# A change to a kernel

A Trainium2 kernel in raw Bass. Each change is traced through the code before it is run; then its result is given, and at the end why.

## The inputs

From the reference program:

~~~python
kernel_name = 'mk_gnn_ffn_d1_gnn_r8_32ab7c'
~~~

The reference program's inputs, by name, type and shape:

~~~text
x: float32 [12500, 256]
src: int32 [212500]
dst: int32 [212500]
L0_gnn_W_layer: float32 [256, 256]
L0_gnn_b_layer: float32 [256]
L0_gnn_w_a1: float32 [1, 256]
L0_gnn_b_a1: float32 [1]
L0_gnn_w_a2: float32 [1, 256]
L0_gnn_b_a2: float32 [1]
L0_ffn_W_gat: float32 [256, 16]
L0_ffn_att_src: float32 [4, 4]
L0_ffn_att_dst: float32 [4, 4]
L0_ffn_b_gat: float32 [16]
L0_ffn_ln_gamma: float32 [16]
L0_ffn_ln_beta: float32 [16]
L0_ffn_W1: float32 [4, 256, 512]
L0_ffn_b1: float32 [4, 512]
L0_ffn_W2: float32 [4, 512, 256]
L0_ffn_b2: float32 [4, 256]
L0_ffn_edge_index: int32 [2, 131072]
~~~

## The kernel

This version passes the check below. Parts that the changes do not touch are left out, as marked.

~~~python
from contextlib import ExitStack, contextmanager
import numpy as np
import concourse.bass as bass
from concourse import mybir
FP32 = mybir.dt.float32
I32 = mybir.dt.int32
BF16 = mybir.dt.bfloat16
ALU = mybir.AluOpType
ACT = mybir.ActivationFunctionType
AX = mybir.AxisListType
P = 128
NODES = 12500
D = 256
TILES = -(-NODES // P)
PADDED = TILES * P
LAST = NODES - (TILES - 1) * P
W = 2048
# ... lines 18 to 20 left out
HE = HEADS * EXPERTS
# ... lines 22 to 25 left out
LOW = (1 << 14) - 1
PAD_ROW = PADDED - 1
GW_IN = 24
# ... lines 29 to 34 left out
        self.cols = 16 * -(-self.tiles // 16)
# ... lines 36 to 38 left out
GNN = Graph(212500)
GATE_EDGES = 131072
GATE_TILES = -(-(GATE_EDGES + NODES) // P)
GC = 66
GATE_CHUNKS = GATE_TILES // GC
assert GATE_CHUNKS * GC == GATE_TILES
BATCH = 6
BATCHES = GC // BATCH
CH = 20
# ... lines 48 to 56 left out
HALF = W // 2
SEVEN = 7
X_RING = 6
MIX_RING = 9
# ... lines 61 to 67 stand in the diff
POINTS = len(SORT_AT)
class Tally:
    def __init__(self, sem, start=0):
        self.sem, self.base, self.local = sem, start, 0
        self.made = 0
    def add(self, ins, k=1):
        ins.then_inc(self.sem, k)
        return self.pass_by(k)
    def pass_by(self, k=1):
        self.local += k
        self.made += k
        return self.n
    @property
    def n(self):
        return self.base + self.local
# ... lines 83 to 108 left out
def sort_asks():
    at, n = [], 59
# ... lines 111 to 134 left out
LATE = -(-MIX_FROM // EXPERTS)
# ... lines 136 to 150 left out
def program(nc, a, out, consts):
    ctx = ExitStack()
    with ctx:
        def sb(name, shape, dt=FP32):
            return ctx.enter_context(nc.sbuf_tensor(name, shape, dt))
        def sem(name):
            return ctx.enter_context(nc.semaphore(name))
        def dram(name, shape, dt=FP32):
            return nc.dram_tensor(name, shape, dt, kind="Internal").ap()
        h_table = dram("h_table", (2 * PADDED, ROW))
        step_blocks = dram("step_blocks", (GNN.q // P, P), I32)
        x1_rows = dram("x1_rows", (TILES // SEVEN, P, SEVEN * D))
        xT_tiles = dram("xT_tiles", (TILES // SEVEN, P, SEVEN * D))
        gate_table = dram("gate_table", (PADDED, GW_IN))
        y_rows = dram("y_rows", (GROUPS, P, EXPERTS * 2 * D))
        MEM = sb("MEM", [P, 30720 + 17552])
        R1, WK = MEM[:, 0:30720], MEM[:, 30720:]
        FK = sb("FK", [P, 1280])
        FI = sb("FI", [P, 1280])
        sort_bufs = [WK[:, 1920 + i * W:1920 + (i + 1) * W] for i in range(2)]
        spare = WK[:, 6016:7040]
        XR = R1[:, 0:TILES * D].rearrange("p (t d) -> p t d", d=D)
        ACC = R1[:, 0:TILES * ROW].rearrange("p (t d) -> p t d", d=ROW)
# ... lines 174 to 180 stand in the diff
        ident, iota_row = sb("ident", [P, P]), sb("iota_row", [P, P])
        signs, part_id = sb("signs", [P, 8]), sb("part_id", [P, 1])
        stat = sb("stat", [P, TILES, 2])
        rstd, shift = sb("rstd", [P, TILES]), sb("shift", [P, TILES])
# ... lines 185 to 192 left out
        block_row = sb("block_row", [1, 2, C], I32)
# ... lines 194 to 196 left out
        ps = ctx.enter_context(nc.psum_tensor("ps", [P, 8 * 512], FP32))
# ... lines 198 to 214 left out
        filled, keys_in = sem("filled"), sem("keys_in")
        dve_done, to_turn, turned = sem("dve_done"), sem("to_turn"), sem("turned")
# ... lines 217 to 219 left out
        xn_ready, xn_turned, xT_ready = sem("xn_ready"), sem("xn_turned"), sem("xT_ready")
        lin_ready, lin_copied = sem("lin_ready"), sem("lin_copied")
        rows_out = [sem(f"rows_out{s}") for s in range(2)]
        idx_ready, gate_idx_ready = sem("idx_ready"), sem("gate_idx_ready")
# ... lines 224 to 229 stand in the diff
        resets_turned, resets_kept = sem("resets_turned"), sem("resets_kept")
        lasts_ready, lasts_turned, chain_ready = sem("lasts_ready"), sem("lasts_turned"), sem("chain_ready")
        chain_turned, falls_ready, weights_turned = sem("chain_turned"), sem("falls_ready"), sem("weights_turned")
        apart, edge_rows, ones_set = sem("apart"), sem("edge_rows"), sem("ones_set")
# ... lines 234 to 269 left out
        NP2 = TILES // 2
# ... lines 271 to 288 left out
        early_idx = WK[:, 5504:5504 + GATE_TILES]
# ... lines 290 to 302 left out
        GACC = R1[0:3 * CH, take(PADDED + P)]
# ... lines 304 to 347 left out
        def _(sp):
# ... lines 349 to 351 left out
            sp.wait_ge(filled, 4)
            def load_keys(rows, cols, parts):
                n = rows.shape[0] // parts
                r, c = (sort_bufs[i].bitcast(I32) for i in range(2))
                sp.dma_start(r[0:parts, 0:n], rows.rearrange("(p c) -> p c", p=parts)).then_inc(keys_in, 16)
                sp.dma_start(c[0:parts, 0:n], cols.rearrange("(p c) -> p c", p=parts)).then_inc(keys_in, 16)
                sp.dma_start(r[0:HEADER_PARTS, n:n + HEADERS], consts["headers"]).then_inc(keys_in, 16)
            load_keys(a["src"], a["dst"], HEADER_PARTS)
            sp.dma_start(w_nat, a["W_layer"].rearrange("(k p) d -> p k d", p=P)).then_inc(w_in, 16)
            for i, name in enumerate(("w_a2", "w_a1")):
                sp.dma_start(wa[:, :, i], a[name][0, :].rearrange("(k p) -> p k", p=P),
                         allow_slow_non_contiguous=True).then_inc(w_in, 16)
            sp.dma_start(bcol[:, :, 0], a["b_layer"].rearrange("(k p) -> p k", p=P),
                         allow_slow_non_contiguous=True).then_inc(w_in, 16)
# ... lines 366 to 373 left out
            def rows(table, width, base, pair):
                for s in range(2):
                    sp.wait_ge(lin_copied, base + pair * 2 + s + 1)
                    sp.dma_start(table[bass.ds((pair * 2 + s) * P, P), :], lin[s][:, 0:width]).then_inc(rows_out[s], 16)
                    if table is h_table:
                        sp.dma_start(table[bass.ds((pair * 2 + s) * P + PADDED, P), :],
# ... lines 380 to 399 stand in the diff
            def load_x(g):
                s = g % X_RING
                if g >= X_RING:
                    sp.wait_ge(x1_out[s], 16 * (g // X_RING))
# ... lines 404 to 431 left out
            sp.dma_start(b1_cols[:, :], a["b1"].rearrange("e f -> (e f)").rearrange("(c p) -> p c", p=P),
                         allow_slow_non_contiguous=True).then_inc(weights_in, 16)
# ... lines 434 to 490 left out
        def _(pool):
            r, c = (sort_bufs[i].bitcast(I32) for i in range(2))
            pool.memset(r, PAD_ROW).then_inc(filled, 1)
            pool.memset(c, 0).then_inc(filled, 1)
            pool.memset(XR[:, TILES - 1, :], 0.0).then_inc(filled, 2)
            pool.wait_ge(w_in, 16 * 7)
            pool.tensor_copy(bcol[:, :, 1:3], bcol[:, :, 0:1].broadcast_to([P, 2, 2])).then_inc(bias_spread, 1)
            for s in range(2):
                pool.wait_ge(rows_out[s], 32 * NP2)
            pool.wait_ge(idx_ready, 1)
            for c in range(CHUNKS):
                if c == 2:
# ... lines 503 to 513 stand in the diff
                                            bass.IndirectOffsetOnAxis(ap=GI.bitcast(I32)[:, q:q + 1], axis=0)
                                            ).then_inc(rows_landed[c % 2], 16)
            pool.wait_ge(xT7_out[0], 16 * 4)
            pool.wait_ge(gate_idx_ready, 1)
            pool.wait_ge(table_out, 16 * SEVENS)
            for c in range(GATE_CHUNKS):
                if c >= GATE_RING:
                    pool.wait_ge(parts_ready, c - GATE_RING + 1)
                for j in range(GC):
                    q = c * GC + j
                    pool.indirect_dma_start(GR[:, c % GATE_RING, j, :], None, gate_table,
                                            bass.IndirectOffsetOnAxis(ap=FI.bitcast(I32)[:, q:q + 1], axis=0)
                                            ).then_inc(gate_landed[c % GATE_RING], 16)
            for i, g in enumerate(finish_order()):
                rows, signal = (x1in[g % MIX_RING], fin_out[g % MIX_RING]) if g < LATE else (x1_late[g - LATE], late_out)
                pool.wait_ge(fin_ready, 2 * (i + 1))
                if g < GROUPS - 1:
                    pool.dma_start(out[2 * g * P:2 * (g + 1) * P, :].rearrange("(t p) d -> p t d", p=P), rows).then_inc(signal, 16)
                else:
                    pool.dma_start(out[(TILES - 2) * P:(TILES - 1) * P, :], rows[:, 0, :]).then_inc(signal, 16)
                    pool.dma_start(out[(TILES - 1) * P:, :], rows[0:LAST, 1, :]).then_inc(signal, 16)
# ... lines 535 to 538 left out
        def _(act):
            for k in range(4):
                act.wait_ge(prep_turned, 4)
                act.copy(proj[:, k % 2, (k // 2) * P:(k // 2 + 1) * P], ps[:, 2048 + k * P:2048 + (k + 1) * P]).then_inc(prep_copied, 1)
            act.wait_ge(prep_turned, 5)
            for kd in range(2):
                act.copy(proj[:, kd, D:D + 2], ps[:, 2560 + 2 * kd:2562 + 2 * kd]).then_inc(prep_copied, 1)
            act.copy(bias_row[:, D:D + 2], ps[0:3, 3072:3074]).then_inc(prep_copied, 1)
# ... lines 547 to 556 left out
            def keep_xT(t, s, first=False):
# ... lines 558 to 560 left out
                act.copy(xT[s], psT[s]).then_inc(xT_ready, 1)
            def keep_lin(t, s, i=None):
# ... lines 563 to 565 left out
                act.copy(lin[s], psL[s]).then_inc(lin_copied, 1)
# ... lines 567 to 569 left out
            with act.Fori(1, NP2 - 1) as i:
                for s in range(2):
                    norm_x(2 * i + 2 + s, s)
                    keep_xT(2 * i + 1 + s, 1 - s)
                    keep_lin(2 * i + s, s, i)
# ... lines 575 to 581 stand in the diff
                c, j = divmod(q, C)
                if j == 0:
                    act.wait_ge(edge_rows, c + 1)
                if q >= HOTS:
                    act.wait_ge(summed, q - HOTS + 1)
                act.activation(hot[:, q % HOTS, :], iota_row[:, :], ACT.Abs,
                               bias=neg_rows[:, c % 2, j:j + 1]).then_inc(apart, 1)
            act.wait_ge(marks_made, 1)
# ... lines 590 to 592 left out
            for c in range(CHUNKS):
                p = c % 2
                act.wait_ge(scores_turned, c + 1)
                act.activation(rings[p][:, :, D], ones_col.broadcast_to([P, C]), ACT.Identity).then_inc(ones_set, 1)
# ... lines 597 to 599 left out
                act.copy(weights[:, p, 0, :], ps_weights[:, 0:C]).then_inc(weights_kept, 1)
# ... lines 601 to 615 left out
            for g in range(SEVENS + 3):
                if g < SEVENS:
                    part = slice(g * SEVEN, (g + 1) * SEVEN)
                    act.wait_ge(moments_ready, g + 1)
                    act.activation(rstd[:, part], stat[:, part, 1], ACT.Sqrt, bias=eps[:, :]).then_inc(deviations, 1)
                if 2 <= g < SEVENS + 2:
                    for b in range(4):
                        part = slice(512 * b, min(512 * b + 512, SEVEN * D))
                        act.wait_ge(norm_turned, 4 * (g - 2) + b + 1)
                        act.copy(turned7[g - 2][:, part], ps[:, part]).then_inc(xT7_ready, 1)
# ... lines 626 to 631 left out
                if g >= 3:
                    act.wait_ge(table_summed, g - 2)
                    act.copy(table7[g - 3], ps7[(g - 3) % 2]).then_inc(table_ready, 1)
# ... lines 635 to 643 left out
            def gate_step(c, k):
                if k == 1:
                    act.wait_ge(edge_scores_turned, c + 1)
                    act.copy(gVM[:, 0, :, 1:P + 1], ps_src).then_inc(sources_kept, 1)
                if k == 4:
# ... lines 649 to 651 left out
                    act.copy(GR[:, c % GATE_RING, :, HE:CH], ps_shares.rearrange("p h t -> p t h")).then_inc(shares_kept, 1)
                if 5 <= k < 5 + BATCHES:
                    plain_hots(c, k - 5)
            def plain_hots(c, b):
                made = c * BATCHES + b
                at = c * GC + b * BATCH
# ... lines 658 to 660 left out
                for j in range(BATCH):
                    act.activation(off_rows[:, j, :], iota_row[:, :], ACT.Abs, scale=-1.0,
                                   bias=rel[:, at + j:at + j + 1]).then_inc(off_made, 1)
# ... lines 664 to 679 left out
        def _(dve):
            done, ask = Tally(dve_done), Tally(to_turn)
            def link(ins, tally=None):
                tally = tally or done
                dve.wait_ge(tally.sem, tally.add(ins))
            back = Tally(turned)
            def answer(n=1):
                dve.wait_ge(turned, back.pass_by(n))
            dve.memset(eps[:, :], EPS).then_inc(dve_done, 1)
            dve.memset(ones_row[:, :], 1.0).then_inc(dve_done, 1)
# ... lines 690 to 705 left out
            def scales(part, signal):
                link(dve.reciprocal(rstd[:, part], rstd[:, part]))
                dve.scalar_tensor_tensor(shift[:, part], stat[:, part, 0], -1.0, rstd[:, part], ALU.mult, ALU.mult).then_inc(signal, 1)
            def node_statistics():
# ... lines 710 to 716 left out
                dve.wait_ge(dve_done, done.n)
                statistics(bn)
                dve.engine_nop().then_inc(stat_ready, 1)
# ... lines 720 to 733 left out
            def sort_units(g, after_seven=None):
# ... lines 735 to 751 left out
                def directed_stage(j, k):
# ... lines 753 to 755 left out
                    for d in range(2):
# ... lines 757 to 759 left out
                        if d:
                            dve.wait_ge(dve_done, done.n)
# ... lines 762 to 776 left out
                for k in range(12, 19):
# ... lines 778 to 791 left out
                    for mm in range(m - 1, -1, -1):
                        yield from stage(mm, None if mm else ask)
                    answer(2)
                    o = sort_bufs[1 - cur[0]]
# ... lines 796 to 798 left out
                    yield
                    link(dve.tensor_tensor(o[:, 1024:2048], ps[:, 0:1024], spare, ALU.max))
                    cur[0] = 1 - cur[0]
                    yield
# ... lines 803 to 841 stand in the diff
                yield
                link(dve.tensor_scalar(e2, e0, 0, None, ALU.is_equal))
                yield
                link(dve.tensor_scalar(e1, e1, 1 + own, None, ALU.add))
                yield
                link(dve.tensor_tensor(e1, e1, e2, ALU.mult))
                yield
# ... lines 849 to 879 stand in the diff
                dve.wait_ge(keys_in, 80)
                link(dve.tensor_scalar(c, c, 1, None, ALU.add))
                yield
                link(dve.tensor_scalar(r, r, 14, TAG, ALU.logical_shift_left, ALU.bitwise_or))
                yield
                link(dve.tensor_tensor(r, r, c, ALU.bitwise_or))
                yield
                def both(width):
                    return sort_bufs[cur[0]][:, 0:width], sort_bufs[1 - cur[0]][:, 0:width]
                def stage(j, width, tally=None):
                    (lo, hi), (olo, ohi) = (halves(v, j) for v in both(width))
                    done.add(dve.tensor_tensor(olo, lo, hi, ALU.min))
                    if width == W:
# ... lines 893 to 896 left out
                def directed_stage(j, k):
# ... lines 898 to 903 left out
                    dve.wait_ge(dve_done, done.n)
                    cur[0] = 1 - cur[0]
                    yield
                def flip(i, tally=None):
                    old, new = both(HALF)
# ... lines 909 to 911 left out
                def cross(m, width, tally):
                    half = width // 2
                    for h in range(2):
                        answer()
                        part = slice(h * half, (h + 1) * half)
# ... lines 917 to 931 left out
                for m in range(7):
# ... lines 933 to 938 left out
                    new = both(HALF)[1]
# ... lines 940 to 947 left out
                old, new = both(W)
# ... lines 949 to 963 left out
                new = both(W)[1].rearrange("p (h b n) -> p h b n", h=2, b=2)
                link(dve.tensor_copy(sv, turned_keys[:, :, 1, :]))
                yield
                done.add(dve.tensor_tensor(new[:, :, 0, :], turned_keys[:, :, 0, :], sv, ALU.min))
                yield
                link(dve.tensor_tensor(new[:, :, 1, :], turned_keys[:, :, 0, :], sv, ALU.max))
                cur[0] = 1 - cur[0]
                yield
                for j in range(8, -1, -1):
                    yield from stage(j, W, None if j else ask)
                answer(2)
                n = (GATE_TILES - HALF + 7) // 8
                done.add(dve.tensor_copy(FK[:, 0:HALF].rearrange("p (q c) -> p c q", c=8),
                                         ps[:, 0:HALF].rearrange("p (c q) -> p c q", c=8)))
# ... lines 978 to 984 stand in the diff
                for w in range(2):
                    link(dve.tensor_tensor(att_prod[:, :, :], gate_w[:, :, 0:HE], att[:, w:w + 1, :].broadcast_to([P, 2, HE]), ALU.mult))
                    link(dve.tensor_reduce(gate_w[:, :, HE + 4 * w:HE + 4 * w + 4],
                                           att_prod[:, :, :].rearrange("p k (h e) -> p k h e", e=EXPERTS), AX.X, ALU.add))
                dve.engine_nop().then_inc(gate_w_ready, 1)
                yield
            units = gate_units()
            def marks(c):
                dve.wait_ge(marks_turned, c + 1)
                done.add(dve.tensor_scalar(brought[:, 2:3], ps_marks[:, 0:1], -1.0, None, ALU.add))
                link(dve.tensor_scalar(EB[:, 1:P + 1], ps_marks, 0.5, BIG, ALU.subtract, ALU.mult), taken)
                dve.tensor_tensor_scan(FSB[:, 1:P + 1], EB[:, 1:P + 1], EB[:, 1:P + 1], BIG, ALU.min,
                                       ALU.min).then_inc(firsts_ready, 1)
            def weights_of(c):
# ... lines 999 to 1015 left out
                dve.wait_ge(dve_done, done.n)
# ... lines 1017 to 1029 left out
                dve.tensor_scalar(MF[:, edges], iota_row[0:C, :], brought[:, 2:3], fall, ALU.is_equal,
                                  ALU.mult).then_inc(falls_ready, 1)
            def add_chunk(c):
# ... lines 1033 to 1035 left out
                for first, n in ((0, 15), (15, C - 15)):
                    _, blocks = nc.values_load_multi_w_load_instructions(
                        block_row[0:1, p, first:first + n],
                        engines=[mybir.EngineType.DVE], min_val=0, max_val=TILES - 1,
                        skip_runtime_bounds_check_because="the blocks are masked and clamped to 0..TILES - 1")
                    for j in range(first, first + n):
                        q = c * C + j
                        if j in SORT_AT:
                            next(units, None)
                        dve.wait_ge(summed, q + 1)
                        target = R1[:, bass.ds(blocks[j - first] * ROW, ROW)]
# ... lines 1047 to 1052 stand in the diff
            marks(0)
            for c in range(CHUNKS):
                weights_of(c)
                add_chunk(c)
                if c < CHUNKS - 1:
                    marks(c + 1)
            for _ in units:
                pass
            dve.wait_ge(added, GNN.steps)
            link(dve.tensor_scalar(rden, ACC[:, :, D], 1e-30, None, ALU.max))
            link(dve.reciprocal(rden, rden))
            def residual(g):
# ... lines 1065 to 1072 left out
                dve.wait_ge(dve_done, done.n)
# ... lines 1074 to 1076 left out
                dve.wait_ge(dve_done, done.n)
                statistics(bn1, slice(SEVEN * g, SEVEN * g + SEVEN))
                dve.engine_nop().then_inc(moments_ready, 1)
# ... lines 1080 to 1082 left out
            for g in range(SEVENS):
                residual(g)
                if g == 0:
                    dve.tensor_copy(FI[:, 0:GATE_TILES].bitcast(I32), early_idx.bitcast(I32)).then_inc(gate_idx_ready, 1)
# ... lines 1087 to 1089 left out
            keys, tmp = FK.bitcast(I32)[:, 0:GATE_TILES], WK[:, 14336:14336 + GATE_TILES].bitcast(I32)
# ... lines 1091 to 1106 left out
            dve.engine_nop().then_inc(flags_taken, 1)
            dve.wait_ge(weights_in, 16 * 5)
            def y_copy(n):
# ... lines 1110 to 1112 left out
                dve.tensor_tensor(ystage[:, n % 4],
                                  ps[:, 2048 + n % 2 * 512:2560 + n % 2 * 512].rearrange("p (t d) -> p t d", t=2),
                                  b2_all[:, n % 4:n % 4 + 1, :].broadcast_to([P, 2, D]), ALU.add).then_inc(y_copied, 1)
            def columns(c, first, n):
                _, at = nc.values_load_multi_w_load_instructions(
# ... lines 1118 to 1120 left out
            def gate_step(c, k):
# ... lines 1122 to 1126 left out
                if k == 0:
# ... lines 1128 to 1136 left out
                    dve.wait_ge(dve_done, done.n)
# ... lines 1138 to 1197 left out
                if 6 <= k < 6 + BATCHES:
                    b = k - 6
                    first = c * GC + b * BATCH
                    at = columns(c, b * BATCH, BATCH)
# ... lines 1202 to 1267 left out
            def mix(g):
# ... lines 1269 to 1271 left out
                for e in range(EXPERTS):
                    for z in range(2):
                        if e:
                            dve.wait_ge(dve_done, before[z])
# ... lines 1276 to 1283 left out
            def late_mix(n):
                g, e = divmod(n, EXPERTS)
                rows = x1_late[g - LATE]
# ... lines 1287 to 1289 left out
                for z in range(2):
                    if e:
                        dve.wait_ge(dve_done, last_of[z])
                    at = 2048 + n % 2 * 512 + z * D
# ... lines 1294 to 1299 left out
                dve.wait_ge(dve_done, done.n)
                if e == EXPERTS - 1:
                    dve.wait_ge(fin_ready, fins.n)
                dve.engine_nop().then_inc(y_copied, 1)
# ... lines 1304 to 1320 left out
        def _(pe):
            asked = Tally(to_turn)
            def asked_for():
                pe.wait_ge(to_turn, asked.pass_by())
            pe.wait_ge(consts_in, 64)
            pe.wait_ge(w_in, 16 * 7)
            pe.wait_ge(dve_done, 3)
            for k in range(4):
                kd, kn = k % 2, k // 2
                pe.transpose(ps[:, 2048 + k * P:2048 + (k + 1) * P], w_nat[:, kn, kd * P:(kd + 1) * P],
                             ident[:, :]).then_inc(prep_turned, 1)
# ... lines 1332 to 1336 left out
            for kn in range(2):
                ins = pe.matmul(ps[0:3, 3072:3074], bcol[:, kn, :], wa[:, kn, :], start=kn == 0, stop=kn == 1)
            ins.then_inc(prep_turned, 1)
            pe.wait_ge(proj_ready, 1)
            def turn_x(t, s, first=False):
                pe.wait_ge(xn_ready, t + 1)
                if not first:
                    pe.wait_ge(xT_ready, t - 1)
                for k in range(2):
                    ins = pe.transpose(psT[s][:, k * P:(k + 1) * P], xn[s][:, k * P:(k + 1) * P], ident[:, :])
                ins.then_inc(xn_turned, 1)
            def project_x(t, s, first=False):
                pe.wait_ge(xT_ready, t + 1)
                if not first:
                    pe.wait_ge(lin_copied, t - 1)
                for k in range(2):
                    pe.matmul(psL[s], xT[s][:, k * P:(k + 1) * P], proj[:, k, :], start=k == 0, stop=False)
                pe.matmul(psL[s], ones_bf[:, :], bias_parts, start=False, stop=True).then_inc(lin_ready, 1)
            def project_pairs(first, last):
                for i in range(first, last):
                    for s in range(2):
                        turn_x(2 * i + 1 + s, 1 - s)
                        project_x(2 * i + s, s)
            turn_x(0, 0, True); turn_x(1, 1, True)
            project_x(0, 0, True); turn_x(2, 0); project_x(1, 1, True)
            with pe.Fori(1, PAIRS_FIRST) as i:
                for s in range(2):
                    turn_x(2 * i + 1 + s, 1 - s)
                    project_x(2 * i + s, s)
            def sort_turn(c, n=16):
                asked_for()
                for i in range(n):
                    ins = pe.transpose(ps[:, i * P:(i + 1) * P], sort_bufs[c][:, i * P:(i + 1) * P], ident[:, :])
                    if i in (n // 2 - 1, n - 1):
# ... lines 1371 to 1386 stand in the diff
                if unit in gate_turns:
                    sort_turn(*gate_turns[unit])
# ... lines 1389 to 1394 stand in the diff
            turn_marks(0)
            for c in range(CHUNKS):
                p = c % 2
                pe.wait_ge(firsts_ready, c + 1)
                pe.transpose(ps_resets, FSB[:, P:P + 1].broadcast_to([C, 2]), ident[0:C, 0:C]).then_inc(resets_turned, 1)
                pe.wait_ge(resets_kept, c + 1)
                pe.wait_ge(rows_landed[p], 16 * C * (c // 2 + 1))
                pe.transpose(ps_scores, rings[p][:, :, D], ident[:, :]).then_inc(scores_turned, 1)
                pe.wait_ge(lasts_ready, c + 1)
                pe.transpose(ps_lasts, FT[:, 390:650].rearrange("p (v n) -> p n v", v=2)[:, P, :],
                             ident[0:C, 0:C]).then_inc(lasts_turned, 1)
                pe.wait_ge(chain_ready, c + 1)
                pe.transpose(ps_chain, chain[:, p, 0:C], ident[0:2, 0:2]).then_inc(chain_turned, 1)
                pe.wait_ge(exp_done, c + 1)
                pe.transpose(ps_weights[:, 0:C], EX[:, 1:P + 1], ident[0:C, 0:C]).then_inc(weights_turned, 1)
                pe.wait_ge(weights_kept, 2 * c + 2)
                pe.wait_ge(falls_ready, c + 1)
                pe.transpose(ps_weights[:, C:2 * C], MF[:, 1:P + 1], ident[0:C, 0:C]).then_inc(falls_turned, 1)
                for j in range(C):
# ... lines 1414 to 1417 left out
                    at = 2048 + q % BANKS * 512
# ... lines 1419 to 1426 left out
            pe.wait_ge(added, GNN.steps)
            def turn_seven(g):
                for z in range(SEVEN):
# ... lines 1430 to 1432 left out
                    for k in range(2):
                        part = slice(z * D + k * P, z * D + (k + 1) * P)
                        ins = pe.transpose(ps[:, part], turned7[g][:, part], ident[:, :])
                    if z % 2 or z == SEVEN - 1:
                        ins.then_inc(norm_turned, 1)
            def project_seven(g):
# ... lines 1439 to 1441 left out
                for z in range(SEVEN):
                    for k in range(2):
                        ins = pe.matmul(ps7[g % 2][:, z * GW_IN:(z + 1) * GW_IN],
                                        turned7[g][:, z * D + k * P:z * D + (k + 1) * P], gate_w[:, k, :],
                                        start=k == 0, stop=k == 1)
                ins.then_inc(table_summed, 1)
# ... lines 1448 to 1454 left out
            def hidden(n):
# ... lines 1456 to 1458 left out
                for f in range(4):
                    if n >= 2:
                        pe.wait_ge(gelu_done, (n - 2) * 4 + (f | 1) + 1)
                    for k in range(2):
                        ins = pe.matmul(ps[:, (n % 2) * 1024 + f * 256:(n % 2) * 1024 + (f + 1) * 256],
                                        w1[:, k, e * HID + f * P:e * HID + (f + 1) * P],
                                        xe[:, g % 2, :, k, :], start=k == 0, stop=k == 1)
                    ins.then_inc(hid_ready, 1)
            def outputs(n):
# ... lines 1468 to 1470 left out
                at = 2048 + n % 2 * 512
                for t in range(2):
                    late = n >= LATE * EXPERTS
                    for f in range(4):
                        ins = pe.matmul(ps[:, at + t * 256:at + (t + 1) * 256],
                                        hidT[:, n % 2, f, t * P:(t + 1) * P], w2[:, 4 * (n % 4) + f, :],
                                        start=f == 0, stop=f == 3 and not late)
                    if late:
                        ins = pe.matmul(ps[:, at + t * 256:at + (t + 1) * 256], ones_row[:, :], b2_all[0:1, n % 4, :],
                                        start=False, stop=True)
                ins.then_inc(y_ready, 1)
            def gate_step(c, k):
# ... lines 1483 to 1489 left out
                if k == 1:
# ... lines 1491 to 1494 left out
                    for h in range(HEADS):
                        ins = pe.transpose(ps_dst[:, h, :], chunk[:, :, HE + 4 + h], ident[:, :])
                    ins.then_inc(edge_scores_turned, 1)
                if k == 2:
# ... lines 1499 to 1501 left out
                    pe.transpose(ps_heads, gVM[:, 1, :, 0], ident[0:GC, 0:GC]).then_inc(ends_turned, 1)
# ... lines 1503 to 1506 left out
                if k == 4:
                    pe.wait_ge(shares_done, c + 1)
                    for h in range(HEADS):
                        ins = pe.transpose(ps_shares[:, h, :], gEX[:, h, 1:P + 1], ident[0:GC, 0:GC])
# ... lines 1511 to 1514 left out
                if 6 <= k < 6 + BATCHES:
# ... lines 1516 to 1519 left out
                    for j in range(BATCH):
                        if j % 3 == 0 and b:
                            pe.wait_ge(agg_added, c * GC + (b - 1) * BATCH + j + 3)
                        at = (psA, psB)[j // 3] + j % 3 * P
                        ins = pe.matmul(ps[0:3 * CH, at:at + P], parts[:, b * BATCH + j].rearrange("p k c -> p (k c)"),
# ... lines 1525 to 1527 left out
            def fold_sums(i):
# ... lines 1529 to 1532 left out
                for t in range(25 * i, min(25 * i + 25, TILES)):
                    at = (psA, psB)[i % 2] + (t - 25 * i) * CH
                    ins = pe.matmul(ps[:, at:at + CH], GACC[:, t * P:(t + 1) * P], fold, start=True, stop=True)
# ... lines 1536 to 1548 left out
def shape_constants():
    part = np.arange(P)
# ... lines 1551 to 1553 left out
    return {
        "ident": np.eye(P, dtype=np.float32),
        "iota_row": np.tile(part.astype(np.float32), (P, 1)),
# ... lines 1557 to 1577 left out
~~~

## The check

Each version is built for the chip and then run in the instruction-level simulator with its race detector on. The run must end, and the outputs must be finite and agree with the reference within bounds. A version can fail by a data race, a semaphore race, a deadlock, NaN or inf, wrong values, a read of memory that it has not written, or a refusal by the build. The simulator fills memory that was never written with NaN and refuses most reads of bytes that still belong to an earlier tile.

## Change 1, to the kernel above

~~~diff
--- before.py
+++ after.py
@@ -61,7 +61,10 @@
 C = 29
 CHUNKS = GNN.steps // C
 assert CHUNKS * C == GNN.steps and CHUNKS % 2 == 0
-PAIRS_FIRST, PAIRS_BETWEEN = 14, 4
+PAIRS_FIRST, PAIRS_BETWEEN = 13, 5
+EARLY = 3 * P
+OVERLAP = P
+assert OVERLAP >= TILES and PAIRS_FIRST + 7 * PAIRS_BETWEEN == TILES // 2 - 1
 BANKS = 3
 HOTS, AHEAD = 4, 2
 SORT_AT = (3, 8, 13, 18, 23)
@@ -174,7 +177,11 @@
         FREE = TILES * ROW
         rings = [v.rearrange("p (s w) -> p s w", w=ROW) for v in
                  (WK[:, 7040:7040 + C * ROW], MEM[:, FREE:FREE + C * ROW])]
-        KS = MEM[:, FREE + 3914:FREE + 3914 + GNN.q]
+        KE, early_mask, early_scratch = FK[:, 0:EARLY], FK[:, EARLY:2 * EARLY], FI[:, 0:2 * EARLY]
+        REST = GNN.q - EARLY
+        KR, rest_mask, rest_scratch = (WK[:, 1920 + first:1920 + last] for first, last in (
+            (0, OVERLAP + REST), (OVERLAP + REST, 2 * (OVERLAP + REST)), (OVERLAP + REST, OVERLAP + 3 * REST)))
+        assert 1920 + OVERLAP + 3 * REST <= 7040
         GI = WK[:, 14496:14496 + GNN.q]
         RV = WK[:, 16416:16416 + GNN.q // 2].bitcast(BF16)
         step_max = WK[:, 17376:17376 + GNN.q // P]
@@ -224,6 +231,7 @@
         headers_made = sem("headers_made")
         rows_landed = [sem(f"rows_landed{s}") for s in range(2)]
         maxima_ready, blocks_out = sem("maxima_ready"), sem("blocks_out")
+        acc_cleared = sem("acc_cleared")
         marks_made, block_row_in = sem("marks_made"), [sem(f"block_row_in{s}") for s in range(2)]
         marks_turned, marks_taken = sem("marks_turned"), sem("marks_taken")
         firsts_ready, scores_turned = sem("firsts_ready"), sem("scores_turned")
@@ -380,20 +388,23 @@
                                      lin[s][:, 1:1 + width]).then_inc(rows_out[s], 16)
             with sp.Fori(0, NP2) as i:
                 rows(h_table, ROW, 0, i)
-            sp.wait_ge(filled, 8)
-            for i in range(2):
-                sp.dma_start(sort_bufs[i].bitcast(I32)[:, 0:HALF],
-                             a["edge_index"][1 - i, :].rearrange("(p c) -> p c", p=P)).then_inc(keys_in, 16)
             sp.dma_start(gate_w[:, :, 0:HE], a["W_gat"].rearrange("(k p) n -> p k n", p=P)).then_inc(gate_w_in, 16)
             for w, name in enumerate(("att_src", "att_dst")):
                 sp.dma_start(att[:, w, :], a[name].rearrange("h e -> (h e)").partition_broadcast(P)).then_inc(gate_w_in, 16)
-            n = GNN.q // P
-            sp.wait_ge(maxima_ready, 1)
-            sp.dma_start(step_blocks.rearrange("j p -> p j"), step_max.bitcast(I32),
-                         allow_slow_non_contiguous=True).then_inc(blocks_out, 16)
-            sp.wait_ge(blocks_out, 16)
+            def store_blocks(i, first, last):
+                sp.wait_ge(maxima_ready, i + 1)
+                sp.dma_start(step_blocks[first:last, :].rearrange("j p -> p j"), step_max[:, first:last].bitcast(I32),
+                             allow_slow_non_contiguous=True).then_inc(blocks_out, 16)
+                sp.wait_ge(blocks_out, 16 * (i + 1))
             blocks_flat = step_blocks.rearrange("j p -> (j p)").rearrange("(o n) -> o n", o=1)
+            store_blocks(0, 0, EARLY // P)
             for c in range(CHUNKS):
+                if c == 2:
+                    store_blocks(1, EARLY // P, GNN.q // P)
+                    sp.wait_ge(filled, 8)
+                    for i in range(2):
+                        sp.dma_start(sort_bufs[i].bitcast(I32)[:, 0:HALF],
+                                     a["edge_index"][1 - i, :].rearrange("(p c) -> p c", p=P)).then_inc(keys_in, 16)
                 if c >= 2:
                     sp.wait_ge(added, (c - 1) * C)
                 sp.dma_start(block_row[:, c % 2, :], blocks_flat[:, c * C:(c + 1) * C]).then_inc(block_row_in[c % 2], 16)
@@ -503,11 +514,10 @@
                     pool.wait_ge(filled, 8)
                     pool.iota(sort_bufs[gate_turn_buffers()[13][0]].bitcast(I32)[:, HALF:W], pattern=[[-1, HALF]],
                               base=2 * P * HALF - 1 - P * HALF, channel_multiplier=-HALF).then_inc(headers_made, 1)
-                if c == 1:
-                    pool.wait_ge(maxima_ready, 1)
-                    pool.wait_ge(marks_made, 1)
                 for j in range(C):
                     q = c * C + j
+                    if q == EARLY:
+                        pool.wait_ge(idx_ready, 2)
                     if c >= 2:
                         pool.wait_ge(summed, q - 2 * C + 1)
                     pool.indirect_dma_start(rings[c % 2][:, j, :], None, h_table,
@@ -575,7 +585,12 @@
             keep_xT(TILES - 1, 1)
             keep_lin(TILES - 2, 0, NP2 - 1)
             keep_lin(TILES - 1, 1, NP2 - 1)
+            for first in range(0, FREE, W):
+                part = slice(first, min(first + W, FREE))
+                act.copy(R1[:, part], iota_row[:, 0:1].broadcast_to([P, part.stop - first])).then_inc(acc_cleared, 1)
             def rows_of(c):
+                if c == EARLY // C:
+                    act.wait_ge(marks_made, 2)
                 act.activation(neg_rows[:, c % 2, :], RV[:, c * C:(c + 1) * C], ACT.Identity, scale=-1.0,
                                bias=1.0).then_inc(edge_rows, 1)
             def distance(q):
@@ -803,39 +818,30 @@
                     for j in range(9, -1, -1):
                         yield from stage(j, ask if k == 18 and j == 0 else None)
                 answer(2)
-            def spread_units(g, keys):
-                link(dve.memset(keys, 0.0))
-                n = g.cols // 16
-                link(dve.tensor_copy(keys[:, 0:g.cols].rearrange("p (q c) -> p c q", c=16),
-                                     ps[:, 0:2048].rearrange("p (c q) -> p c q", c=16)[:, :, 0:n]))
-                yield
-                bufs = [WK[:, 1920 + i * g.q:1920 + (i + 1) * g.q].bitcast(I32) for i in range(4)]
-                cu, at = keys.bitcast(I32), -1
+            def sorted_columns(keys, first, last):
+                return (keys.rearrange("p (q c) -> p c q", c=16),
+                        ps[:, 0:2048].rearrange("p (c q) -> p c q", c=16)[:, :, first // 16:last // 16])
+            def spread_units(keys, mask):
+                cu, moving = keys.bitcast(I32), mask.bitcast(I32)
                 for bit in range(6, -1, -1):
                     by = 1 << bit
-                    mask, moving = bufs[0], bufs[1]
-                    at = 2 if at != 2 else 3
-                    new = bufs[at]
-                    link(dve.tensor_scalar(mask, cu, 31 - 21 - bit, 31, ALU.logical_shift_left, ALU.arith_shift_right))
-                    link(dve.tensor_tensor(moving, cu, mask, ALU.bitwise_and))
-                    yield
-                    link(dve.tensor_tensor(new, cu, moving, ALU.bitwise_xor))
-                    o = new if bit else keys.bitcast(I32)
-                    if not bit:
-                        link(dve.tensor_copy(o[:, 0:by], new[:, 0:by]))
-                    link(dve.tensor_tensor(o[:, by:], new[:, by:], moving[:, :-by], ALU.bitwise_or))
-                    cu = o
+                    link(dve.tensor_scalar(moving, cu, 31 - 21 - bit, 31, ALU.logical_shift_left, ALU.arith_shift_right))
+                    link(dve.tensor_tensor(moving, cu, moving, ALU.bitwise_and))
+                    link(dve.tensor_tensor(cu, cu, moving, ALU.bitwise_xor))
+                    link(dve.tensor_tensor(cu[:, by:], cu[:, by:], moving[:, :-by], ALU.bitwise_or))
                     yield
             dve.wait_ge(filled, 4)
             dve.wait_ge(keys_in, 48)
             for _ in sort_units(GNN, node_statistics):
                 pass
-            for _ in spread_units(GNN, KS):
+            link(dve.tensor_copy(*sorted_columns(KE, 0, EARLY)))
+            for _ in spread_units(KE, early_mask):
                 pass
             ready = Tally(idx_ready)
-            def index_units(keys, n, own, dest, scratch, last):
+            def index_units(keys, n, own, dest, rows, scratch, last):
                 k_int = keys.bitcast(I32)
-                e0, e1, e2 = (scratch[:, i * n:(i + 1) * n].bitcast(I32) for i in range(3))
+                e0 = rows.bitcast(I32)
+                e1, e2 = (scratch[:, i * n:(i + 1) * n].bitcast(I32) for i in range(2))
                 link(dve.tensor_scalar(e0, k_int, LOW, None, ALU.bitwise_and))
                 yield
                 link(dve.tensor_scalar(e1, k_int, 14, LOW, ALU.logical_shift_right, ALU.bitwise_and))
@@ -849,31 +855,42 @@
                 link(dve.tensor_tensor(e0, e0, e1, ALU.add))
                 yield
                 last(dve.tensor_scalar(dest.bitcast(I32), e0, -1, 0, ALU.add, ALU.max))
-            for _ in index_units(KS, GNN.q, PADDED, GI, WK[:, 1920:], lambda ins: link(ins, ready)):
+            def row_marks(keys, dest, scratch):
+                k_int, n = keys.bitcast(I32), dest.shape[1]
+                e0, e1 = (scratch[:, i * n:(i + 1) * n].bitcast(I32) for i in range(2))
+                link(dve.tensor_scalar(e0, k_int, LOW, None, ALU.bitwise_and))
+                link(dve.tensor_scalar(e0, e0, 1, None, ALU.min))
+                link(dve.tensor_scalar(e1, k_int, 14, 127, ALU.logical_shift_right, ALU.bitwise_and))
+                link(dve.scalar_tensor_tensor(dest, e1, 1, e0, ALU.add, ALU.mult), rows_marked)
+            def step_maxima(part):
+                answer()
+                top, n = step_max[:, part], part.stop - part.start
+                link(dve.tensor_reduce(top, ps[:, 0:n * P].rearrange("p (j n) -> p j n", n=P), AX.X, ALU.max))
+                link(dve.tensor_scalar(top.bitcast(I32), top.bitcast(I32), 21, 127,
+                                       ALU.logical_shift_right, ALU.bitwise_and))
+                link(dve.tensor_scalar(top.bitcast(I32), top.bitcast(I32), TILES - 1, None, ALU.min), maxima)
+            def ask_for_steps():
+                dve.engine_nop().then_inc(to_turn, 1)
+                ask.pass_by()
+            rows_marked, maxima = Tally(marks_made), Tally(maxima_ready)
+            for _ in index_units(KE, EARLY, PADDED, GI[:, 0:EARLY], GI[:, 0:EARLY], early_scratch, lambda ins: link(ins, ready)):
                 pass
-            dve.engine_nop().then_inc(to_turn, 1)
-            ask.pass_by()
-            k_int = KS.bitcast(I32)
-            e0, e1 = (WK[:, 1920 + i * GNN.q:1920 + (i + 1) * GNN.q].bitcast(I32) for i in range(2))
-            link(dve.tensor_scalar(e0, k_int, LOW, None, ALU.bitwise_and))
-            link(dve.tensor_scalar(e0, e0, 1, None, ALU.min))
-            link(dve.tensor_scalar(e1, k_int, 14, 127, ALU.logical_shift_right, ALU.bitwise_and))
-            dve.scalar_tensor_tensor(RV, e1, 1, e0, ALU.add, ALU.mult).then_inc(marks_made, 1)
-            dve.wait_ge(marks_made, 1)
-            n = GNN.q // P
-            answer()
-            link(dve.tensor_reduce(step_max, ps[:, 0:GNN.q].rearrange("p (j n) -> p j n", n=P), AX.X, ALU.max))
-            link(dve.tensor_scalar(step_max.bitcast(I32), step_max.bitcast(I32), 21, 127,
-                                   ALU.logical_shift_right, ALU.bitwise_and))
-            dve.tensor_scalar(step_max.bitcast(I32), step_max.bitcast(I32), TILES - 1, None,
-                              ALU.min).then_inc(maxima_ready, 1)
-            dve.engine_nop().then_inc(filled, 4)
-            dve.wait_ge(lin_copied, TILES)
-            done.add(dve.memset(R1[:, 0:FREE], 0.0))
+            done.add(dve.memset(KR[:, GNN.cols - EARLY + OVERLAP:], 0.0))
+            link(dve.tensor_copy(*sorted_columns(KR[:, 0:GNN.cols - EARLY + OVERLAP], EARLY - OVERLAP, GNN.cols)))
+            ask_for_steps()
+            row_marks(KE, RV[:, 0:EARLY], early_scratch)
+            step_maxima(slice(0, EARLY // P))
             for v, value in ((T1[:, 0:1], -BIG), (MF[:, 0:1], -BIG), (FSB[:, 0:1], BIG), (EB[:, 129:130], BIG),
                              (chain[:, 1, C:C + 1], -BIG)):
                 done.add(dve.memset(v, value))
-            dve.wait_ge(dve_done, done.n)
+            for _ in spread_units(KR, rest_mask):
+                pass
+            for _ in index_units(KR[:, OVERLAP:], REST, PADDED, GI[:, EARLY:], GI[:, EARLY:], rest_scratch, lambda ins: link(ins, ready)):
+                pass
+            ask_for_steps()
+            row_marks(KR[:, OVERLAP:], RV[:, EARLY:], rest_scratch)
+            step_maxima(slice(EARLY // P, GNN.q // P))
+            dve.engine_nop().then_inc(filled, 4)
             def gate_units():
                 cur = [0]
                 r, c = (sort_bufs[i].bitcast(I32)[:, 0:HALF] for i in range(2))
@@ -978,7 +995,7 @@
                 link(dve.tensor_copy(FK[:, HALF:HALF + 8 * n].rearrange("p (q c) -> p c q", c=8),
                                      ps[:, HALF:W].rearrange("p (c q) -> p c q", c=8)[:, :, 0:n]))
                 yield
-                yield from index_units(FK[:, 0:GATE_TILES], GATE_TILES, 0, early_idx, WK[:, 1920:],
+                yield from index_units(FK[:, 0:GATE_TILES], GATE_TILES, 0, early_idx, early_idx, WK[:, 1920:],
                                        lambda ins: link(ins, Tally(early_idx_ready)))
                 yield
                 dve.wait_ge(gate_w_in, 48)
@@ -1047,6 +1064,8 @@
                         at = 2048 + q % BANKS * 512
                         if q:
                             dve.wait_ge(added, q)
+                        else:
+                            dve.wait_ge(acc_cleared, -(-FREE // W))
                         dve.scalar_tensor_tensor(target, target, falls[:, p, j:j + 1], ps[:, at:at + ROW],
                                                  ALU.mult, ALU.add).then_inc(added, 1)
             taken, lasts = Tally(marks_taken), Tally(lasts_ready)
@@ -1371,16 +1390,17 @@
                         ins.then_inc(turned, 1)
             for n, c in enumerate(turn_buffers()):
                 sort_turn(c)
-                if n % 2 and n // 2 < 7:
+                if n % 2:
                     project_pairs(PAIRS_FIRST + n // 2 * PAIRS_BETWEEN, PAIRS_FIRST + (n // 2 + 1) * PAIRS_BETWEEN)
-            project_pairs(PAIRS_FIRST + 7 * PAIRS_BETWEEN, NP2 - 1)
-            turn_x(TILES - 1, 1)
-            project_x(TILES - 2, 0)
-            project_x(TILES - 1, 1)
-            asked_for()
-            for j in range(GNN.q // P):
-                ins = pe.transpose(ps[:, j * P:(j + 1) * P], KS[:, j * P:(j + 1) * P], ident[:, :])
-            ins.then_inc(turned, 1)
+                if n == 13:
+                    turn_x(TILES - 1, 1)
+                    project_x(TILES - 2, 0)
+                    project_x(TILES - 1, 1)
+            for keys, n in ((KE, EARLY // P), (KR[:, OVERLAP:], REST // P)):
+                asked_for()
+                for j in range(n):
+                    ins = pe.transpose(ps[:, j * P:(j + 1) * P], keys[:, j * P:(j + 1) * P], ident[:, :])
+                ins.then_inc(turned, 1)
             gate_turns = dict(zip(sort_asks(), gate_turn_buffers()))
             def turn_at(c, point):
                 unit = c * POINTS + point
@@ -1389,6 +1409,8 @@
             def turn_marks(c):
                 if c:
                     pe.wait_ge(marks_taken, c)
+                if c == EARLY // C:
+                    pe.wait_ge(marks_made, 2)
                 pe.transpose(ps_marks, RV[:, c * C:(c + 1) * C], ident_bf[:, :]).then_inc(marks_turned, 1)
             pe.wait_ge(lin_copied, TILES)
             pe.wait_ge(marks_made, 1)
~~~

### Trace

**Step 1. Hunks.**
- Constants: `PAIRS_FIRST, PAIRS_BETWEEN` become 13, 5; `EARLY` = 384, `OVERLAP` = 128.
- `KS` gives way to `KE`, `early_mask` (FK), `early_scratch` (FI), and `KR`, `rest_mask`, `rest_scratch` (WK from 1920).
- New semaphore `acc_cleared`.
- SP: gate weights load earlier; the block store is split in two; the gate keys load at `c == 2`.
- Pool: the `c == 1` waits go; a wait on `idx_ready` 2 comes at `q == EARLY`.
- ACT: clears R1; `rows_of` waits for `marks_made` 2 at chunk 13.
- DVE: `spread_units`, `index_units`, marks and maxima run in two parts; the memset of R1 goes; `index_units` takes `rows`; q = 0 waits for `acc_cleared`.
- PE: pairs are redistributed; two transposing passes into `ps`; `turn_marks` waits at chunk 13.

**Step 2. Sizes.** TILES = 98, PADDED = 12544, and ROW = 257 fits the D+2 projected columns, so FREE = 25186. The graph has 225000/128 → 1758 tiles, cols = 1760. GI at 14496 and RV at 16416 give q = 1920; 64 chunks of 29 give 1856 steps. REST = 1536. KR has 1664 columns; the scratch ends at 1920+128+4608 = 6656, under 7040, where rings[0] begins. FK needs 768 of 1280 columns, and so does FI. The assert on pairs: 13 + 35 = 48 = 49 − 1. All hold.

**Step 3. Does the split spread give the same columns?** A key moves right by bits 21..27, at most 97. Outputs 0..383 come only from inputs 0..383, which KE holds; what moves past 383 falls off at `moving[:, :-by]`. Outputs from 384 need inputs from 287 on; KR starts at column 256. Inputs below 256 land at 352 at most. The copy covers `sorted_columns(..., 256, 1760)`: q from 16 to 110, 94 × 16 = 1504 columns, shape [P,16,94] on both sides. `memset(KR[:, 1504:])` fills the other 160. No column is unwritten, and none differs.

**Step 4. Are the in-place operations safe?** `moving` is mask, then `cu & mask` on the same elements; `cu ^ moving` likewise. The shifted read is from `moving`, a different buffer from the output `cu[:, by:]`. Each is inside `link`, which waits for its own completion, as the Trainium skill's VectorE page requires for a read after a write on that engine. The final `tensor_scalar(dest, e0)` now has identical input and output patterns; that page's two-port hazard concerns partial overlap, so it does not bite.

**Step 5. Is `ps` overwritten before KR is copied?** The last sort turn leaves keys in banks 0..3. KE's copy comes first, KR's copy is linked, and only then does `ask_for_steps()` raise `to_turn`. PE's first pass writes `ps[:, 0:384]` after `asked_for()`. DVE reads it after `answer()`. The second ask follows the linked first reduction; PE then writes 0:1536 and DVE reads 12 × 128. Each pass raises `turned` by one and each `answer()` takes one. PE and DVE never share these banks unordered.

**Step 6. PE pairs.** Fori covers 1..12. At n = 1 pairs 13..17, n = 3 18..22, n = 13 43..47; then `turn_x(97)`, `project_x(96)`, `project_x(97)`. Would an n = 15 exist, now that `n // 2 < 7` is gone? In `sort_units`, `range(12, 19)` has seven rounds; each shows a turn back by `answer(2)` and needs a turn in, and k = 18, j = 0 asks once more: 15 turns, n = 0..14. The body of `turn_buffers` is left out, but this count fits the seven-way old guard. ACT and SP do not wait for DVE's sort after the node statistics, so PE's work at n = 13 cannot hold up n = 14 for ever.

**Step 7. Clearing by ACT.** `iota_row[:, 0:1]` is 0 in every partition, since iota_row tiles 0..127 along the row. PE waited `consts_in` 64 and ACT waited `prep_turned`, so its arrival is ordered if iota_row is among those four loads (those lines are left out). Trips: columns 0..2047, a middle one 12288..14335, the last 24576..25185 with 610. That is 13 increments, and `-(-FREE // W)` is 13. The XR reads: the last normalised tile reaches PE through `xn_ready` and returns through `xn_turned` before the keep_xT and keep_lin calls ahead of the loop. DVE's statistics precede `stat_ready`. The accumulator's first read-modify-write at q = 0 waits for all 13; q > 0 follows by `added`.

**Step 8. Pool without the chunk 1 waits.** rings[1] is MEM 25186..32638, meaning WK 0..1918; KS lay inside it, hence the old waits. KR begins at WK 1920 and KE is in FK, so no key is there now. Setup buffers that might share the range are left out, but Pool first waits `rows_out[s]` for 32·49, which follows all projections and copies, and `idx_ready` 1, which follows the sort. GI[:, 0:384] is complete at that point; `e0` of the rest uses GI[:, 384:], disjoint from gathered columns until q = 384 (c = 13, j = 7), where `idx_ready` 2 is waited.

**Step 9. RV at the boundary.** Chunk 12 reads 348..376; chunk 13 reads 377..405 and crosses 384. 384 // 29 = 13, so both ACT and PE wait for `marks_made` 2 there. Blocks: chunks 0 and 1 read 0..57 of `step_blocks`; the second store writes from 384 and is waited by `blocks_out` 32 before chunk 2 loads. step_max columns 0..2 and 3..14 are disjoint.

**Step 10. Can DVE's first unit deadlock?** At chunk 0, j = 3 it waits `keys_in` 80, while the key DMAs have moved to SP's `c == 2`. SP there waits `maxima_ready` 2 and `filled` 8, both given in DVE's setup before `marks(0)`, and issues the keys before `added` ≥ 29 is waited. So 48 + 32 arrives. Pool's header iota waits for the same `filled` 8. The sort buffers overlap KR, but PE's reads of KR precede the second `answer()`, DVE's are linked, and `filled` rises afterwards.

**Step 11. Remaining places.** The five small memsets are counted in `done`, and the following links wait for the total, so the removed wait is replaced. Removing DVE's wait on `lin_copied` leaves PE's own `lin_copied` wait in place before `turn_marks(0)`. For the gate, `rows` = early_idx is written at the first unit, WK 5504..6625; e1 and e2 end at 4164, and the sort buffers were already transposed and copied to FK. `gate_w` and `att` load earlier; their allocations are left out, and nothing printed places them on busy memory.

**Step 12. Forecast.** No printed line leads to a failure. The riskiest new access is ACT's write over XR and ACC, closed by `dve.wait_ge(acc_cleared, -(-FREE // W))` on one side and the xn_ready/xn_turned chain on the other. Left-out aliases and the turn count keep some doubt. The version should pass.

Verdict before the run: it passes the check (chance of passing: 81 in 100).

### Result

The version passed the check. It also gave the right result on a Trainium2 chip.

## Why change 1 passed

A near version failed with a data race:

~~~text
RaceCondition: Single-core race (core 0)
WRITE(MEM) without proper synchronization with prior op WRITE(MEM) which is DVE instruction #663, but this WRITE is only synchronized with DVE instructions through #661. The current op is SDMA packets on SWDGE queue 0 (qPoolDynamic) engines 0,1,2,3,4,5,6,7,8,9,10,11,12,13,14,15 (#50 on engine 0).
Prior Instruction I-26379 : DVE TensorCopy out=[dt.float32@MEM_set+30720:[[48272, 128], [1, 16], [16, 94]]] in=[dt.float32@ps_set+16:[[4096, 128], [128, 16], [1, 94]]]  update:S[dve_done]++1
[cut]
~~~

From that version to this one (the hunks that bear on the fault; 2 others are left out):

~~~diff
--- before.py
+++ after.py
@@ -178,9 +178,9 @@
         rings = [v.rearrange("p (s w) -> p s w", w=ROW) for v in
                  (WK[:, 7040:7040 + C * ROW], MEM[:, FREE:FREE + C * ROW])]
-        KE, early_mask, early_scratch = FK[:, 0:EARLY], FK[:, EARLY:2 * EARLY], FI[:, 0:3 * EARLY]
+        KE, early_mask, early_scratch = FK[:, 0:EARLY], FK[:, EARLY:2 * EARLY], FI[:, 0:2 * EARLY]
         REST = GNN.q - EARLY
-        KR, rest_mask = WK[:, 0:OVERLAP + REST], WK[:, OVERLAP + REST:2 * (OVERLAP + REST)]
-        rest_scratch = WK[:, OVERLAP + REST:OVERLAP + REST + 3 * REST]
-        assert OVERLAP + 4 * REST <= 7040
+        KR, rest_mask, rest_scratch = (WK[:, 1920 + first:1920 + last] for first, last in (
+            (0, OVERLAP + REST), (OVERLAP + REST, 2 * (OVERLAP + REST)), (OVERLAP + REST, OVERLAP + 3 * REST)))
+        assert 1920 + OVERLAP + 3 * REST <= 7040
         GI = WK[:, 14496:14496 + GNN.q]
         RV = WK[:, 16416:16416 + GNN.q // 2].bitcast(BF16)
@@ -839,7 +839,8 @@
                 pass
             ready = Tally(idx_ready)
-            def index_units(keys, n, own, dest, scratch, last):
+            def index_units(keys, n, own, dest, rows, scratch, last):
                 k_int = keys.bitcast(I32)
-                e0, e1, e2 = (scratch[:, i * n:(i + 1) * n].bitcast(I32) for i in range(3))
+                e0 = rows.bitcast(I32)
+                e1, e2 = (scratch[:, i * n:(i + 1) * n].bitcast(I32) for i in range(2))
                 link(dve.tensor_scalar(e0, k_int, LOW, None, ALU.bitwise_and))
                 yield
@@ -885,5 +886,5 @@
             for _ in spread_units(KR, rest_mask):
                 pass
-            for _ in index_units(KR[:, OVERLAP:], REST, PADDED, GI[:, EARLY:], rest_scratch, lambda ins: link(ins, ready)):
+            for _ in index_units(KR[:, OVERLAP:], REST, PADDED, GI[:, EARLY:], GI[:, EARLY:], rest_scratch, lambda ins: link(ins, ready)):
                 pass
             ask_for_steps()
~~~

The passing layout rests on where `KR` begins. `rings[1]` is `MEM[:, FREE:FREE + C * ROW]`. FREE is 98 · 257 = 25186 and C · ROW is 7453, so the ring covers MEM 25186..32638, that is WK 0..1918.

The change drops Pool's chunk 1 waits on `maxima_ready` and `marks_made`. Chunk 1 can then be gathered once `idx_ready` reaches 1, while DVE still prepares the remaining keys. `(WK[:, 1920 + first:1920 + last] ...` puts all of KR, mask and scratch at WK 1920 or later, past the ring.

The near version had `KR ... = WK[:, 0:OVERLAP + REST]`. Its message names the DVE TensorCopy into `MEM_set+30720` (WK 0), shape 16 × 94: the `sorted_columns` copy into KR. A SWDGE write, likely a chunk 1 gather (slots 21 to 28 reach WK), was ordered only through DVE #661, not #663. #661 is likely the instruction that raises `idx_ready`.

Shifting the old size would need 1920 + 128 + 4 · 1536 = 8192, over 7040. Hence `e0 = rows.bitcast(I32)` puts one scratch array in `GI[:, EARLY:]`, and 6656 suffices. The deciding rule, that two unordered writes to one address race, comes from the message.

The trace in hindsight. The forecast was right. Step 8 decided it: it computed the ring as WK 0..1918, saw why the chunk 1 waits had existed, and set KR at 1920 against it. It also found `e0` in GI disjoint from the gathered columns. Step 12 ranks ACT's clear as riskiest; the near run shows the ring against KR was the narrow place, one column clear. Left-out lines or guesses carry step 6 (fifteen turns; ACT and SP not waiting on the sort), step 7 (constant loads, the statistics wait) and step 11 (placement of `gate_w` and `att`). The pass settles for the checker the turn count's doubt and the unseen aliases, and the chip run gave the right result.

To carry over. When a change removes a consumer's waits so that gathers start while preparation continues, compute the address range of each gather slot in the shared buffer and check it against every scratch array still being written, the base offset of new views included.
